# A change to a kernel

A Trainium2 kernel in Tile for eight cores. Each change is traced through the code before it is run; then its result is given, and at the end why.

## The inputs

From the reference program:

~~~python
kernel_name = 'mk_sandwich_d1_jaxref_r2_a9e720'
_drawn_inputs = setup_float32
def setup_float32(seed: int=0):
    np.random.seed(seed)
    _w = jnp.asarray
    def _L0_attn_setup():
        import jax, jax.numpy as jnp
        import numpy as np
        H = 16
        W = 128
        NEG = -1000000000.0
        key = jax.random.key(0)
        k1, k2 = jax.random.split(key)
        x = jax.random.normal(k1, (4, 2048, 512), dtype=jnp.float32)
        w_qkv = jax.random.normal(k2, (512, 1536), dtype=jnp.float32) * 0.02
        return {'x': x, 'w_qkv': w_qkv}
    _L0_attn_in = _L0_attn_setup()
    def _L0_ffn_setup():
        import jax, jax.numpy as jnp
        import numpy as np
        B, S, H, F, E = (8, 1024, 512, 2048, 8)
        INIT_LAMBDA = 0.2
        key = jax.random.key(0)
        ks = jax.random.split(key, 12)
        std = 0.02
        return {'hidden_states': jax.random.normal(ks[0], (B, S, H), jnp.float32), 'gate_w1': jax.random.normal(ks[1], (H, H), jnp.float32) * 0.01, 'gate_b1': jnp.zeros((H,), jnp.float32), 'gate_w2': jax.random.normal(ks[2], (E, H), jnp.float32) * 0.01, 'gate_b2': jnp.full((E,), INIT_LAMBDA, jnp.float32), 'W1': jax.random.normal(ks[3], (F, H), jnp.float32) * std, 'b1': jax.random.normal(ks[4], (F,), jnp.float32) * std, 'W2': jax.random.normal(ks[5], (H, F), jnp.float32) * std, 'b2': jax.random.normal(ks[6], (H,), jnp.float32) * std, 'TW1': jax.random.normal(ks[7], (E, F, H), jnp.float32) * std, 'Tb1': jax.random.normal(ks[8], (E, F), jnp.float32) * std, 'TW2': jax.random.normal(ks[9], (E, H, F), jnp.float32) * std, 'Tb2': jax.random.normal(ks[10], (E, H), jnp.float32) * std}
    _L0_ffn_in = _L0_ffn_setup()
    _d = {'L0_attn_x': _L0_attn_in['x'], 'L0_attn_w_qkv': _L0_attn_in['w_qkv'], 'L0_ffn_gate_w1': _L0_ffn_in['gate_w1'], 'L0_ffn_gate_b1': _L0_ffn_in['gate_b1'], 'L0_ffn_gate_w2': _L0_ffn_in['gate_w2'], 'L0_ffn_gate_b2': _L0_ffn_in['gate_b2'], 'L0_ffn_W1': _L0_ffn_in['W1'], 'L0_ffn_b1': _L0_ffn_in['b1'], 'L0_ffn_W2': _L0_ffn_in['W2'], 'L0_ffn_b2': _L0_ffn_in['b2'], 'L0_ffn_TW1': _L0_ffn_in['TW1'], 'L0_ffn_Tb1': _L0_ffn_in['Tb1'], 'L0_ffn_TW2': _L0_ffn_in['TW2'], 'L0_ffn_Tb2': _L0_ffn_in['Tb2']}
    _x0 = _d['L0_attn_x']
    _d['L0_attn_x'] = jax.random.normal(jax.random.fold_in(jax.random.key(0), 1), (4, 2048, 512), dtype=_x0.dtype)
    del _x0
    return _d
def setup_float32(seed=0):
    import zlib
    import numpy as np
    out = dict(_drawn_inputs(seed))
    spreads = {'L0_ffn_gate_b1': (0.0, 0.737), 'L0_ffn_gate_b2': (0.20000000298023224, 0.2)}
    factors = {'L0_ffn_gate_w1': 3.548, 'L0_ffn_Tb1': 4.153, 'L0_ffn_Tb2': 2.72}
    for name, (base, spread) in spreads.items():
        noise = np.random.default_rng([zlib.crc32(name.encode()), seed]).standard_normal(out[name].shape)
        drawn = base * np.exp(spread * noise) if base else spread * noise
        out[name] = jnp.asarray(drawn.astype(out[name].dtype))
    for name, factor in factors.items():
        out[name] = (out[name] * factor).astype(out[name].dtype)
    return out
def setup_inputs():
    return {k: jnp.asarray(v).astype(jnp.bfloat16) for k, v in setup_float32(0).items()}
~~~

## The kernel

This version passes the check below.

~~~python
from concourse import bass, mybir
from concourse.masks import make_identity
import concourse.tile as tile
BF = mybir.dt.bfloat16
F32 = mybir.dt.float32
ACT = mybir.ActivationFunctionType
ALU = mybir.AluOpType
AX = mybir.AxisListType
from concourse.libnrt import PhysicalAddress, get_dma_mask_from_physical, logical_to_physical_core_id
EPS = 1e-5
def phys_core(arm, rank):
    return logical_to_physical_core_id(arm.logical - arm.logical % 8 + rank, arm.node_id_4 & 1, trn_type="TRN2")
def input_shard_spec():
    c8 = ("core_a", "core_b", "hbm")
    return {
        "L0_attn_x": (("core_a", "core_b"), None, None),
        "L0_ffn_W1": (c8, None),
        "L0_ffn_W2": (None, c8),
        "L0_ffn_TW1": (None, c8, None),
        "L0_ffn_TW2": (None, None, c8),
    }
def kernel(tc, ins, outs):
    nc = tc.nc
    out = outs[0]
    x = ins["L0_attn_x"]
    P = 128
    SC = 32 ** -0.5
    ET = mybir.EngineType
    PE, AC, DV, PL = ET.PE, ET.Activation, ET.DVE, ET.Pool
    from contextlib import ExitStack
    with ExitStack() as es:
        pp = es.enter_context(tc.tile_pool(name="persist", bufs=1))
        big = es.enter_context(tc.tile_pool(name="big", bufs=2))
        sm = es.enter_context(tc.tile_pool(name="small", bufs=6))
        wk = es.enter_context(tc.tile_pool(name="work", bufs=2))
        W1r = pp.tile([P, 2, 8, 4, 128], BF, name="W1r")
        W2r = pp.tile([P, 2, 8, 512], BF, name="W2r")
        wq = W1r[:].rearrange("p a r k f -> p (a r k f)")[:, 0:6144].rearrange("p (k n) -> p k n", k=4)
        pst = ExitStack()
        psS = pst.enter_context(tc.tile_pool(name="psS", bufs=5, space=bass.MemoryType.PSUM))
        psM = pst.enter_context(tc.tile_pool(name="psM", bufs=3, space=bass.MemoryType.PSUM))
        pid = nc.sync.partition_id()
        half = pid % 2
        x1 = pp.tile([P, 9, 512], BF, name="x1")
        wv = ins["L0_attn_w_qkv"][:, :].rearrange("(k p) n -> p k n", p=P)
        for k in range(2):
            nc.scalar.dma_start(out=wq[:, k, 0:1024], in_=wv[:, k, 0:1024])
        for j in range(9):
            off = (half * (15 - 2 * j) + j) * 128
            nc.sync.dma_start(out=x1[:, j], in_=x[0, bass.ds(off, 128), :])
            if j == 2:
                for k in range(2, 4):
                    nc.sync.dma_start(out=wq[:, k, 0:1024], in_=wv[:, k, 0:1024])
            if j == 5:
                nc.sync.dma_start(out=wq[:, :, 1024:1536], in_=wv[:, :, 1024:1536])
        gw1T = pp.tile([P, 4, 512], BF, name="gw1T")
        nc.sync.dma_start_transpose(out=gw1T[:], in_=ins["L0_ffn_gate_w1"][:, :])
        w2n = pp.tile([8, 512], BF, name="w2n")
        nc.sync.dma_start(out=w2n[:], in_=ins["L0_ffn_gate_w2"][:, :])
        b2c = pp.tile([8, 1], BF, name="b2c")
        nc.sync.dma_start(out=b2c[:], in_=ins["L0_ffn_gate_b2"][:].rearrange("(p o) -> p o", o=1))
        bn = pp.tile([4, 128], BF, name="bn")
        nc.sync.dma_start(out=bn[:], in_=ins["L0_ffn_gate_b1"][:].rearrange("(a b) -> a b", b=128))
        tb1 = pp.tile([9, 2048], BF, name="tb1")
        nc.sync.dma_start(out=tb1[0:8], in_=ins["L0_ffn_Tb1"][:, :])
        nc.sync.dma_start(out=tb1[8:9], in_=ins["L0_ffn_b1"][:].rearrange("(a b) -> a b", a=1))
        tb2 = pp.tile([9, 512], BF, name="tb2")
        nc.sync.dma_start(out=tb2[0:8], in_=ins["L0_ffn_Tb2"][:, :])
        nc.sync.dma_start(out=tb2[8:9], in_=ins["L0_ffn_b2"][:].rearrange("(a b) -> a b", a=1))
        tw1 = big.tile([P, 16, 512], BF, tag="big", name="tw1")
        tw2 = big.tile([P, 32, 256], BF, tag="big", name="tw2")
        w1n = pp.tile([P, 2, 512], BF, name="w1n")
        w2m = pp.tile([P, 4, 256], BF, name="w2m")
        nc.sync.dma_start(out=w1n[:], in_=ins["L0_ffn_W1"][:, :].rearrange("(k p) n -> p k n", p=P))
        nc.sync.dma_start(out=w2m[:], in_=ins["L0_ffn_W2"][:, :].rearrange("(k p) n -> p k n", p=P))
        def LD(e):
            if e < 8:
                nc.sync.dma_start(out=tw1[16 * e:16 * e + 16], in_=ins["L0_ffn_TW1"][e].rearrange("(g f) h -> f g h", f=16))
            else:
                e -= 8
                nc.sync.dma_start(out=tw2[16 * e:16 * e + 16], in_=ins["L0_ffn_TW2"][e].rearrange("(g h) f -> h g f", h=16))
        ident = pp.tile([P, P], BF, name="ident")
        make_identity(nc, ident[:])
        nhalf = pp.tile([P, 1], F32, name="nhalf")
        nc.gpsimd.memset(nhalf[:], -0.5)
        onec = pp.tile([P, 1], F32, name="onec")
        nc.gpsimd.memset(onec[:], 1.0)
        gmask = pp.tile([P, 16], F32, name="gmask")
        ex8 = pp.tile([8, 8, 16], BF, name="ex8")
        w2rep = pp.tile([P, 4, P], BF, name="w2rep")
        gb1 = pp.tile([P, 4], F32, name="gb1")
        gb1n = pp.tile([P, 4], F32, name="gb1n")
        xh2T = pp.tile([P, 4, 1024], BF, name="xh2T")
        hp = pp.tile([P, 4, 5], F32, name="hp")
        hs = pp.tile([P, 4], BF, name="hs")
        hsf = pp.tile([P, 4], F32, name="hsf")
        hsall = pp.tile([P, 8, 4], BF, name="hsall")
        ri = pp.tile([P, 8, 16], F32, name="ri")
        idr = ident[:].unsqueeze(1).broadcast_to([P, 4, 128])
        def mm_tile(shape, dt):
            return psM.tile(shape, dt, tag="mm", name="mm")
        def prep_first(_):
            nc.vector.tensor_reduce(out=gmask[:], in_=ident[:].rearrange("p (e f) -> p f e", f=16), axis=AX.X, op=ALU.add)
            nc.vector.tensor_copy(out=ex8[:], in_=ident[0:8, 0:8].unsqueeze(2).broadcast_to([8, 8, 16]))
        def prep_misc():
            e8 = ex8[:].rearrange("p a b -> p (a b)")
            pw = mm_tile([P, 4, 128], F32)
            for ob in range(4):
                nc.tensor.matmul(pw[:, ob], w2n[:, ob * 128:(ob + 1) * 128], e8, start=True, stop=True)
            nc.vector.tensor_scalar_mul(out=w2rep[:], in0=pw[:], scalar1=1.0 / 2048)
            pb = mm_tile([P, 4], BF)
            nc.tensor.transpose(pb[:], bn[:], ident[0:4, 0:4])
            nc.vector.tensor_copy(out=gb1[:], in_=pb[:])
            nc.vector.tensor_scalar_mul(out=gb1n[:], in0=gb1[:], scalar1=-1.0)
            for o, cn in enumerate((384.0, 512.0, 0.0, 128.0)):
                nc.vector.tensor_scalar_mul(out=hp[:, o, 2:3], in0=gb1[:, o:o + 1], scalar1=cn)
        def ln_stats(src):
            st = sm.tile([P, 6], F32, tag="bnst", name="bnst")
            nc.vector.bn_stats(out=st[:], in_=src)
            return ln_rest(st[:])
        def ln_rest(st):
            ag = sm.tile([P, 2], F32, tag="bnag", name="bnag")
            nc.vector.bn_aggr(out=ag[:], in_=st)
            ve = sm.tile([P, 1], F32, tag="ve", name="ve")
            nc.vector.tensor_scalar_add(out=ve[:], in0=ag[:, 1:2], scalar1=EPS)
            rs = sm.tile([P, 1], F32, tag="rs", name="rs")
            nc.gpsimd.tensor_tensor(out=rs[:], in0=ve[:], in1=nhalf[:, 0:1], op=ALU.pow)
            return ag[:, 0:1], rs[:]
        def ln_apply(dst, src, m, rs, eng=nc.vector):
            eng.tensor_scalar(out=dst, in0=src, scalar1=m, scalar2=rs, op0=ALU.subtract, op1=ALU.mult)
        def WU(n):
            wt = mm_tile([P, 4, 128], F32)
            for _ in range(n):
                nc.tensor.matmul(wt[:], ident[:], idr, start=True, stop=True)
        with tc.tile_pool(name="attn", bufs=1) as pa, tc.manual_schedule(engines={PE, AC, DV, PL, ET.SP}):
            QT = pa.tile([P, 4, 1024], BF, name="QT")
            KT = pa.tile([P, 4, 1280], BF, name="KT")
            V = pa.tile([P, 10, 16, 33], BF, name="V")
            nc.gpsimd.memset(V[:, 1:10, :, 32:33], 1.0)
            xT = [pa.tile([P, 4, 384], BF, name=f"xT{c}") for c in range(3)]
            xh = {}
            blk = {}
            dmy = sm.tile([1, 8], F32, tag="dmy", name="dmy")
            st1 = {}
            def As(w):
                st1[w] = ln_stats(x1[:, w])
            def Ap(w):
                xh[w] = wk.tile([P, 512], BF, tag="xh", bufs=5, name="xh")
                ln_apply(xh[w][:], x1[:, w], *st1[w], eng=nc.gpsimd if w >= 6 else nc.vector)
            def T(w):
                c, i = divmod(w, 3)
                if c:
                    nc.sync.dma_start_transpose(out=xT[c][:, :, i * 128:(i + 1) * 128], in_=xh[w][:])
                    return
                pt = mm_tile([P, 4, 128], BF)
                for k in range(4):
                    nc.tensor.transpose(pt[:, k], xh[w][:, k * 128:(k + 1) * 128], ident[:])
                nc.scalar.copy(out=xT[c][:, :, i * 128:(i + 1) * 128], in_=pt[:])
            def QK(c, g, which):
                dst, col = ((QT, 0), (KT, 512))[which]
                n = 384 if (c < 2 or which) else 256
                ps = mm_tile([P, 512], F32)
                for k in range(4):
                    nc.tensor.matmul(ps[:, :n], wq[:, k, col + g * 128:col + (g + 1) * 128], xT[c][:, k, :n], start=(k == 0), stop=(k == 3))
                e = nc.scalar.copy if (c == 0 and which) else nc.vector.tensor_copy
                o = c * 384 + which * 128
                e(out=dst[:, g, o:o + n], in_=ps[:, :n])
            def VV(w):
                c, i = divmod(w, 3)
                ps = mm_tile([P, 512], F32)
                for k in range(4):
                    nc.tensor.matmul(ps[:], xT[c][:, k, i * 128:(i + 1) * 128], wq[:, k, 1024:1536], start=(k == 0), stop=(k == 3))
                (nc.scalar.copy if w < 3 else nc.vector.tensor_copy)(out=V[:, w + 1, :, 0:32], in_=ps[:].rearrange("p (h e) -> p h e", e=32))
            def s_tiles():
                t = [psS.tile([P, 512], F32, tag="sc", name="sc") for _ in range(4)]
                return t, [pa.tile([P, 1024], BF, tag="PT", bufs=22, name="PT") for _ in range(2)]
            def s_exp(ps, pt):
                for r, a in enumerate(ps):
                    nc.scalar.activation(out=pt[r // 2][:, (r % 2) * 512:(r % 2) * 512 + 512], in_=a[:], func=ACT.Exp, scale=SC)
            def D1(w, gp):
                q0 = max(w - 1, 0)
                ps, pt = s_tiles()
                for gg in range(2):
                    for r in range(4):
                        g, o = gp * 2 + gg, (r % 2) * 512 + gg * 256
                        nc.tensor.matmul(ps[r][:, gg * 256:gg * 256 + 256], KT[r * 32:r * 32 + 32, g, (w + 1) * 128:(w + 2) * 128], QT[r * 32:r * 32 + 32, g, q0 * 128:q0 * 128 + 256], start=True, stop=True)
                        for q in range(2):
                            blk[(w, q0 + q, g * 4 + r)] = pt[r // 2][:, o + q * 128:o + (q + 1) * 128]
                s_exp(ps, pt)
            def D2(w, n):
                ps, pt = s_tiles()
                for g in range(4):
                    for r in range(4):
                        o = (r % 2) * 512 + g * 128
                        nc.tensor.matmul(ps[r][:, g * 128:g * 128 + 128], KT[r * 32:r * 32 + 32, g, (w + 1) * 128:(w + 2) * 128], QT[r * 32:r * 32 + 32, g, n * 128:(n + 1) * 128], start=True, stop=True)
                        blk[(w, n, g * 4 + r)] = pt[r // 2][:, o:o + 128]
                s_exp(ps, pt)
            att = {}
            xh2 = {}
            def PV(n, hf):
                ks = [w for w in (n - 1, n, n + 1) if w >= 0]
                if hf == 0:
                    att[n] = wk.tile([P, 512], BF, tag="att", bufs=3, name="att")
                ps = mm_tile([P, 8, 33], F32)
                for hh in range(8):
                    h = hf * 8 + hh
                    for w in ks:
                        nc.tensor.matmul(ps[:, hh], blk[(w, n, h)], V[:, w + 1, h], start=(w == ks[0]), stop=(w == ks[-1]))
                norm(n, hf, ps)
            def norm(n, hf, ps):
                r = ri[:, n, hf * 8:hf * 8 + 8]
                nc.vector.reciprocal(out=r, in_=ps[:, :, 32])
                nc.vector.tensor_tensor(out=att[n][:, hf * 256:(hf + 1) * 256].rearrange("p (h e) -> p h e", e=32), in0=ps[:, :, 0:32], in1=r.unsqueeze(2).broadcast_to([P, 8, 32]), op=ALU.mult)
            st2 = {}
            def L1(n):
                st2[n] = ln_stats(att[n][:])
            half_st = {}
            def LH(n, hf):
                if hf == 0:
                    half_st[n] = sm.tile([P, 2, 6], F32, tag="bnst2", name="bnst2")
                nc.vector.bn_stats(out=half_st[n][:, hf], in_=att[n][:, hf * 256:(hf + 1) * 256])
                if hf == 1:
                    st2[n] = ln_rest(half_st[n][:])
            def L2(n):
                y = wk.tile([P, 512], BF, tag="y", name="y")
                ln_apply(y[:], att[n][:], *st2[n], eng=nc.gpsimd if n < 4 else nc.vector)
                (nc.gpsimd if n < 6 else nc.vector).tensor_tensor(out=x1[:, n], in0=x1[:, n], in1=y[:], op=ALU.add)
                if n >= 6:
                    st2[n] = ln_stats(x1[:, n])
            def LS(n):
                st2[n] = ln_stats(x1[:, n])
            def L3(n):
                xh2[n] = wk.tile([P, 512], BF, tag="xh2", bufs=4, name="xh2")
                ln_apply(xh2[n][:], x1[:, n], *st2[n])
            def T3(n):
                if n < 5:
                    nc.sync.dma_start_transpose(out=xh2T[:, :, n * 128:(n + 1) * 128], in_=xh2[n][:])
                    return
                if n == 7:
                    for e, k0 in ((nc.scalar.copy, 0), (nc.vector.tensor_copy, 2)):
                        pt = mm_tile([P, 2, 128], BF)
                        for k in range(2):
                            nc.tensor.transpose(pt[:, k], xh2[n][:, (k0 + k) * 128:(k0 + k + 1) * 128], ident[:])
                        e(out=xh2T[:, k0:k0 + 2, n * 128:(n + 1) * 128], in_=pt[:])
                    return
                pt = mm_tile([P, 4, 128], BF)
                for k in range(4):
                    nc.tensor.transpose(pt[:, k], xh2[n][:, k * 128:(k + 1) * 128], ident[:])
                nc.scalar.copy(out=xh2T[:, :, n * 128:(n + 1) * 128], in_=pt[:])
            cnt = pp.tile([P, 1], F32, name="cnt")
            okn = pp.tile([1, 1], mybir.dt.int32, name="okn")
            pfl = []
            def FL(k):
                if k == 0:
                    t1 = wk.tile([P, 128], F32, tag="fl", bufs=2, name="fl")
                    t2 = wk.tile([P, 128], F32, tag="fl", bufs=2, name="fl")
                    rr = ri[:].rearrange("p n h -> p (n h)")
                    nc.vector.tensor_scalar(out=t1[:], in0=rr, scalar1=1e-20, scalar2=None, op0=ALU.is_ge)
                    nc.vector.scalar_tensor_tensor(out=t2[:], in0=rr, scalar=1e20, in1=t1[:], op0=ALU.is_le, op1=ALU.mult, accum_out=cnt[:])
                elif k == 1:
                    pfl.append(mm_tile([1, 1], F32))
                    nc.tensor.matmul(pfl[0][:], cnt[:], onec[:], start=True, stop=True)
                else:
                    nc.vector.tensor_copy(out=okn[:], in_=pfl[0][:])
            def HS(_):
                nc.vector.tensor_reduce(out=hsf[:], in_=hp[:, :, 0:4], axis=AX.X, op=ALU.add)
            gcol = (0, 1, 3, 4)
            def G(c, o):
                t0, n = ((0, 384), (384, 256), (640, 256), (896, 128))[c]
                ps = mm_tile([P, 384], F32)
                for k in range(4):
                    nc.tensor.matmul(ps[:, :n], gw1T[:, k, o * 128:(o + 1) * 128], xh2T[:, k, t0:t0 + n], start=(k == 0), stop=(k == 3))
                gj = wk.tile([P, 384], BF, tag="gj", name="gj")
                if (c == 0 and o < 2) or (c == 3 and o % 2):
                    nc.vector.tensor_scalar(out=gj[:, :n], in0=ps[:, :n], scalar1=gb1n[:, o:o + 1], scalar2=0.0, op0=ALU.max, op1=ALU.add, accum_out=hp[:, o, gcol[c]:gcol[c] + 1])
                else:
                    nc.scalar.activation(out=gj[:, :n], in_=ps[:, :n], func=ACT.Relu, bias=gb1[:, o:o + 1], accum_out=hp[:, o, gcol[c]:gcol[c] + 1])
            def DG(w):
                nc.scalar.activation(out=dmy[:], in_=gb1[0:1, 0:1].broadcast_to([1, 8]), func=ACT.Gelu_apprx_tanh)
            env = dict(As=As, Ap=Ap, L1=L1, LH=LH, HS=HS, FL=FL, WU=WU, PMa=prep_first, L2=L2, L3=L3, LS=LS, DG=DG, T=T, QK=QK, VV=VV, D1=D1, D2=D2, PV=PV, T3=T3, G=G, LD=LD, PM=prep_misc)
            def run(text):
                for tok in text.split():
                    name, *a = tok.split(":")
                    if name == "QKb":
                        c, g = map(int, a)
                        QK(c, g, 0)
                        QK(c, g, 1)
                    else:
                        env[name](*map(int, a))
            def slow():
                for n in range(8):
                    off = (half * (15 - 2 * n) + n) * 128
                    nc.sync.dma_start(out=x1[:, n], in_=x[0, bass.ds(off, 128), :])
                nc.vector.tensor_copy(out=KT[:, :, 0:128], in_=KT[:, :, 128:256])
                nc.gpsimd.memset(V[:, 0], 0.0)
                nc.gpsimd.memset(hp[:, :, 0:4], 0.0)
                hq = pp.tile([P, 4], F32, name="hq")
                at = pp.tile([P, 512], BF, name="at")
                xo = pp.tile([P, 512], BF, name="xo")
                qg = pp.tile([P, 128], BF, name="qg")
                kg = pp.tile([P, 384], BF, name="kg")
                with tc.For_i(0, 8) as n:
                    with tc.For_i(0, 4) as g:
                        po = mm_tile([P, 4, 33], F32)
                        nc.vector.tensor_copy(out=qg[:], in_=QT[:, bass.ds(g, 1), bass.ds(n * 128, 128)].rearrange("p a t -> p (a t)"))
                        nc.vector.tensor_copy(out=kg[:], in_=KT[:, bass.ds(g, 1), bass.ds(n * 128, 384)].rearrange("p a t -> p (a t)"))
                        for r in range(4):
                            ps = psS.tile([P, 384], F32, tag="sc", name="ssc")
                            nc.tensor.matmul(ps[:], qg[r * 32:r * 32 + 32], kg[r * 32:r * 32 + 32], start=True, stop=True)
                            mx = sm.tile([P, 1], F32, tag="mx", name="mx")
                            nc.vector.tensor_reduce(out=mx[:], in_=ps[:], axis=AX.X, op=ALU.max)
                            nm = sm.tile([P, 1], F32, tag="nm", name="nm")
                            nc.vector.tensor_scalar_mul(out=nm[:], in0=mx[:], scalar1=-SC)
                            e = pa.tile([P, 1024], BF, tag="PT", bufs=22, name="e")
                            nc.scalar.activation(out=e[:, 0:384], in_=ps[:], func=ACT.Exp, scale=SC, bias=nm[:])
                            pt = mm_tile([P, 3, 128], BF)
                            for i in range(3):
                                nc.tensor.transpose(pt[:, i], e[:, i * 128:(i + 1) * 128], ident[:])
                            eT = pa.tile([P, 1024], BF, tag="PT", bufs=22, name="eT")
                            nc.vector.tensor_copy(out=eT[:, 0:384], in_=pt[:].rearrange("p a b -> p (a b)"))
                            for i in range(3):
                                nc.tensor.matmul(po[:, r], eT[:, i * 128:(i + 1) * 128], V[:, bass.ds(n + i, 1), bass.ds(g * 4 + r, 1)], start=(i == 0), stop=(i == 2))
                        rc = sm.tile([P, 4], F32, tag="rc", name="rc")
                        nc.vector.reciprocal(out=rc[:], in_=po[:, :, 32])
                        nc.vector.tensor_tensor(out=at[:, bass.ds(g * 128, 128)].rearrange("p (h e) -> p h e", e=32), in0=po[:, :, 0:32], in1=rc[:].unsqueeze(2).broadcast_to([P, 4, 32]), op=ALU.mult)
                    xn = x1[:, bass.ds(n, 1)].rearrange("p a f -> p (a f)")
                    m, rs = ln_stats(at[:])
                    ln_apply(xo[:], at[:], m, rs)
                    nc.vector.tensor_tensor(out=xn, in0=xn, in1=xo[:], op=ALU.add)
                    m, rs = ln_stats(xn)
                    ln_apply(xo[:], xn, m, rs)
                    pt = mm_tile([P, 4, 128], BF)
                    for k in range(4):
                        nc.tensor.transpose(pt[:, k], xo[:, k * 128:(k + 1) * 128], ident[:])
                    nc.vector.tensor_copy(out=xh2T[:, :, bass.ds(n * 128, 128)], in_=pt[:])
                with tc.For_i(0, 7) as n:
                    for o in range(4):
                        ps = mm_tile([P, 128], F32)
                        for k in range(4):
                            nc.tensor.matmul(ps[:], gw1T[:, k, o * 128:(o + 1) * 128], xh2T[:, k, bass.ds(n * 128, 128)], start=(k == 0), stop=(k == 3))
                        gj = wk.tile([P, 384], BF, tag="gj", name="gj")
                        nc.scalar.activation(out=gj[:, 0:128], in_=ps[:], func=ACT.Relu, bias=gb1[:, o:o + 1], accum_out=hq[:, o:o + 1])
                    nc.vector.tensor_tensor(out=hp[:, :, 0], in0=hp[:, :, 0], in1=hq[:], op=ALU.add)
                for o in (1, 3):
                    nc.vector.tensor_scalar_mul(out=hp[:, o, 2:3], in0=gb1[:, o:o + 1], scalar1=128.0)
            run("""
            PMa:0 As:0 As:1 Ap:0 WU:17 T:0 WU:3 As:2 Ap:1 T:1 WU:3 Ap:2 T:2 WU:4 QKb:0:0 QKb:0:1 As:3
            D1:0:0 As:4 QKb:0:2 Ap:3 QKb:0:3 T:3
            D1:0:1 Ap:4 As:5 VV:0 T:4
            D1:1:0 VV:1 Ap:5 T:5 As:6 Ap:6
            D1:1:1 VV:2 QK:1:0:0 As:7 Ap:7 QK:1:1:0
            D2:1:2 QK:1:2:0 QK:1:3:0 PV:0:0 As:8 Ap:8
            D1:2:0 PV:0:1 QK:1:0:1 L1:0 T:6 T:7 T:8
            D1:2:1 QK:1:1:1 L2:0 QK:1:2:1 PM LD:0 LD:1
            D2:2:3 PV:1:0 PV:1:1 QK:1:3:1 LS:0 LD:2 LD:3
            D1:3:0 L1:1 VV:3
            D1:3:1 L3:0 L2:1 VV:4 T3:0 LD:4 LD:5
            D2:3:4 PV:2:0 PV:2:1 LS:1 LD:6
            D1:4:0 L1:2 QK:2:0:0 L3:1 VV:5
            D1:4:1 L2:2 QK:2:1:0 QK:2:2:0 T3:1 LD:7 LD:8
            D2:4:5 PV:3:0 PV:3:1 LS:2 QK:2:3:0
            D1:5:0 L1:3 QK:2:0:1 L3:2 QK:2:1:1 T3:2 LD:9 LD:10
            D1:5:1 L2:3 QK:2:2:1 VV:6
            D2:5:6 PV:4:0 PV:4:1 LS:3
            D1:6:0 L1:4 QK:2:3:1 VV:7 L3:3 T3:3 LD:11 LD:12
            D1:6:1 L2:4 VV:8 G:0:0
            D1:7:0 LS:4 PV:5:0 PV:5:1
            D1:7:1 L1:5 PV:6:0 L3:4 T3:4 LD:13 LD:14 LD:15 G:0:1
            D2:6:7 L2:5 PV:6:1 L1:6
            D2:8:7 LS:5 L2:6 G:0:2 G:0:3 PV:7:0 LH:7:0 PV:7:1 LH:7:1 L3:5 L3:6 G:1:0 G:1:1 G:1:2 T3:5 T3:6 G:1:3 L2:7 FL:0 G:2:0 G:2:1 G:2:2
            FL:1 L3:7 FL:2 T3:7 G:2:3
            """)
            okv = nc.values_load(okn[:], min_val=0, max_val=16384)
            with tc.If(okv < 16384, preferred_fallthrough_block=False):
                slow()
            HS(0)
            for o in range(4):
                G(3, o)
            nc.vector.tensor_tensor(out=hs[:], in0=hsf[:], in1=hp[:, :, 4], op=ALU.add)
            DG(0)
        pst.close()
        with tc.tile_pool(name="ffn", bufs=1) as pf, tc.tile_pool(name="psF", bufs=8, space=bass.MemoryType.PSUM, reuse_waits="tile") as psF:
            stage = pf.tile([P, 8, 8, 512], BF, name="stage")
            def f_tile(shape, dt=F32):
                return psF.tile(shape, dt, tag="f", name="f")
            def s_buf(i):
                return stage[:, 4 + i].rearrange("p (b t) (k f) -> p b t k f", t=2, k=4)
            with tc.collective(replica_groups=[list(range(8))], shared_outs=[hsall[:], W1r[:], W2r[:]], sems=5) as cc:
                s = cc.sems
                inc = cc.remote_dma_broadcast_einops(hsall[:], hs[:], remote_sem=s[0], repeat="R p f -> S p R f")
                cc.wait_inc(s[0], inc, acquire=[hsall[:]])
                def m_tile(wt, fb, u, warm=0):
                    hbs = [(u * 2 + i, f_tile([P, 4, 128])) for i in range(2)]
                    for hb, ps in hbs:
                        lhs = w1n[:, fb, hb * 128:(hb + 1) * 128] if wt == 0 else w2m[:, hb, fb * 128:(fb + 1) * 128]
                        for _ in range(warm):
                            nc.tensor.matmul(ps[:], lhs, idr, start=True, stop=True)
                        warm = 0
                        nc.tensor.matmul(ps[:], lhs, idr, start=True, stop=False)
                    return hbs
                def m_add(wt, fb, hbs, S):
                    for hb, ps in hbs:
                        for q in range(8):
                            lhs = tw1[:, fb * 8 + q, hb * 128:(hb + 1) * 128] if wt == 0 else tw2[:, hb * 8 + q, fb * 128:(fb + 1) * 128]
                            nc.tensor.matmul(ps[:, :, q * 16:(q + 1) * 16], lhs, G[:], start=False, stop=(q == 7))
                        (nc.vector.tensor_copy if hb == 1 else nc.scalar.copy)(out=S[:, :, 0, hb], in_=ps[:])
                        nc.vector.tensor_copy(out=S[:, :, 1, hb], in_=S[:, :, 0, hb])
                def m_send(wt, fb, S):
                    dst = (W1r[:, fb].rearrange("p r k f -> p r (k f)"), W2r[:, fb])[wt]
                    sem = s[1 + wt * 2 + fb]
                    inc = cc.remote_dma_broadcast_einops(dst, S.rearrange("p b t k f -> p (b t) (k f)"), remote_sem=sem, rearrange="R P S F -> S P R F")
                    cc.wait_inc(sem, inc, acquire=[dst])
                with tc.manual_schedule(engines={PE, AC, DV}):
                    pg = f_tile([P, 4])
                    t00 = [m_tile(0, 0, u) for u in range(2)]
                    t01 = [m_tile(0, 1, 0, warm=0)]
                    nc.tensor.matmul(pg[:], ex8[:].rearrange("p a b -> p (a b)"), b2c[:].broadcast_to([8, 4]), start=True, stop=False)
                    hv = hsall[:].rearrange("p (b t) o -> p t o b", t=2)
                    for t in range(2):
                        for ob in range(4):
                            nc.tensor.matmul(pg[:], w2rep[:, ob], hv[:, t, ob], start=False, stop=(t == 1 and ob == 3))
                    G = pp.tile([P, 4, 16], BF, name="G")
                    nc.vector.tensor_tensor(out=G[:], in0=gmask[:].unsqueeze(1).broadcast_to([P, 4, 16]), in1=pg[:].unsqueeze(2).broadcast_to([P, 4, 16]), op=ALU.mult)
                    go = pp.tile([9, P], BF, name="go")
                    nc.gpsimd.memset(go[:], 1.0)
                    vb = nc.vector.partition_id() // 2
                    S00 = s_buf(0)
                    for hbs in t00:
                        m_add(0, 0, hbs, S00)
                    m_send(0, 0, S00)
                    pg8 = f_tile([8, 4])
                    nc.tensor.matmul(pg8[:], ident[0:8, 0:8], b2c[:].broadcast_to([8, 4]), start=True, stop=False)
                    for t in range(2):
                        for ob in range(4):
                            nc.tensor.matmul(pg8[:], w2rep[:, ob].rearrange("p (e f) -> p f e", f=16)[:, 0], hv[:, t, ob], start=False, stop=(t == 1 and ob == 3))
                    g8 = pp.tile([8, 4], F32, name="g8")
                    nc.vector.tensor_copy(out=g8[:], in_=pg8[:])
                    nc.vector.tensor_copy(out=go[0:8, :], in_=g8[:, bass.ds(vb, 1)].broadcast_to([8, P]))
                    t01.append(m_tile(0, 1, 1))
                    S01 = s_buf(1)
                    for hbs in t01:
                        m_add(0, 1, hbs, S01)
                    m_send(0, 1, S01)
                    pmb = f_tile([P, 16])
                    for fb in range(16):
                        nc.tensor.matmul(pmb[:, fb:fb + 1], tb1[:, fb * 128:(fb + 1) * 128], go[:, 0:1], start=True, stop=True)
                    mb1 = pp.tile([P, 16], F32, name="mb1")
                    nc.vector.tensor_copy(out=mb1[:], in_=pmb[:])
                    t10 = [m_tile(1, 0, u) for u in range(2)]
                    S10 = s_buf(2)
                    for hbs in t10:
                        m_add(1, 0, hbs, S10)
                    m_send(1, 0, S10)
                    pb2 = f_tile([P, 512])
                    nc.tensor.matmul(pb2[:], go[:], tb2[:], start=True, stop=True)
                    mb2 = pp.tile([P, 512], BF, name="mb2")
                    t11 = [m_tile(1, 1, u) for u in range(2)]
                    S11 = s_buf(3)
                    for hbs in t11:
                        m_add(1, 1, hbs, S11)
                    m_send(1, 1, S11)
                    nc.vector.tensor_copy(out=mb2[:], in_=pb2[:])
            with tc.collective(replica_groups=[list(range(8))], shared_outs=[stage[:]], sems=8) as cc, tc.manual_schedule(engines={PE}):
                s = cc.sems
                uT = [big.tile([P, 16, 512], BF, tag="big", name="uT") for _ in range(2)]
                for fb in range(2):
                    for c in range(2):
                        for R in range(8):
                            ps = f_tile([P, 512])
                            for k in range(4):
                                nc.tensor.matmul(ps[:], W1r[:, fb, R, k], xh2T[:, k, c * 512:(c + 1) * 512], start=(k == 0), stop=(k == 3))
                            nc.scalar.activation(out=uT[c][:, fb * 8 + R], in_=ps[:], func=ACT.Gelu_apprx_tanh, bias=mb1[:, R * 2 + fb:R * 2 + fb + 1])
                for j in range(8):
                    c, t = divmod(j, 4)
                    lhs = [(uT[c][:, fb * 8 + R, t * 128:(t + 1) * 128], fb, R) for fb in range(2) for R in range(8)]
                    y = wk.tile([P, 512], BF, tag="y", name="y")
                    if j < 7:
                        ps = f_tile([P, 512])
                        for i, (l, fb, R) in enumerate(lhs):
                            nc.tensor.matmul(ps[:], l, W2r[:, fb, R], start=(i == 0), stop=(i == 15))
                        z = wk.tile([P, 512], F32, tag="z", name="z")
                        nc.vector.tensor_tensor(out=z[:], in0=ps[:], in1=mb2[:], op=ALU.add)
                        m, rs = ln_stats(z[:])
                        ln_apply(y[:], z[:], m, rs)
                    else:
                        st = sm.tile([P, 2, 6], F32, tag="bnst2", name="bnst2")
                        zz = []
                        for hf in range(2):
                            cs = slice(hf * 256, hf * 256 + 256)
                            ps = f_tile([P, 256])
                            nc.tensor.matmul(ps[:], go[:], tb2[:, cs], start=True, stop=False)
                            for i, (l, fb, R) in enumerate(lhs):
                                nc.tensor.matmul(ps[:], l, W2r[:, fb, R, cs], start=False, stop=(i == 15))
                            nc.vector.bn_stats(out=st[:, hf], in_=ps[:])
                            zz.append((cs, ps))
                        m, rs = ln_rest(st[:])
                        for cs, ps in zz:
                            ln_apply(y[:, cs], ps[:], m, rs)
                    ot = stage[:, j, 0]
                    nc.vector.tensor_tensor(out=ot, in0=x1[:, j], in1=y[:], op=ALU.add)
                    for arm in tc.SwitchCoreId([mybir.EngineType.Pool, mybir.EngineType.SP], n=256):
                        rank = arm.logical % 8
                        src = phys_core(arm, rank)
                        dst = phys_core(arm, 0)
                        pa = PhysicalAddress.from_phys(dst)
                        if rank:
                            cc.remote_dma(stage[:, j, rank], ot, remote_sem=s[j], pid=pa.pnc, routing_id=pa.rid, dma_engine_mask=get_dma_mask_from_physical(src, dst))
                        else:
                            if j == 0:
                                cc.wait_entry_barrier(synchronizes=[])
                            n = sum(bin(get_dma_mask_from_physical(phys_core(arm, r), dst)).count("1") for r in range(1, 8))
                            cc.wait_inc(s[j], n, acquire=[stage[:, j]])
                            for t2 in range(2):
                                jj = 15 - j if t2 else j
                                nc.sync.dma_start(out=out[:, jj * 128:(jj + 1) * 128, :].rearrange("b p f -> p b f"), in_=stage[:, j].rearrange("p (b t) f -> p t b f", t=2)[:, t2])
~~~

## The check

Each version is built for the chip and then run in the instruction-level simulator with its race detector on. The run must end, and the outputs must be finite and agree with the reference within bounds. A version can fail by a data race, a semaphore race, a deadlock, NaN or inf, wrong values, a read of memory that it has not written, or a refusal by the build. The simulator fills memory that was never written with NaN and refuses most reads of bytes that still belong to an earlier tile. Tile gives a tile its slot at its first write; tiles of one tag take their slots in the order in which the code first writes them, while other ready work may be reordered; a deadlock over slots is found when the kernel is built.

## Change 1, to the kernel above

~~~diff
--- before.py
+++ after.py
@@ -91,10 +91,12 @@
         gb1 = pp.tile([P, 4], F32, name="gb1")
         gb1n = pp.tile([P, 4], F32, name="gb1n")
         xh2T = pp.tile([P, 4, 1024], BF, name="xh2T")
-        hp = pp.tile([P, 4, 5], F32, name="hp")
-        hs = pp.tile([P, 4], BF, name="hs")
+        hp = pp.tile([P, 4, 6], F32, name="hp")
+        hs = pp.tile([P, 2, 4], BF, name="hs")
         hsf = pp.tile([P, 4], F32, name="hsf")
-        hsall = pp.tile([P, 8, 4], BF, name="hsall")
+        st7 = pp.tile([P, 2], F32, name="st7")
+        rs7 = pp.tile([P, 1], F32, name="rs7")
+        hsall = pp.tile([P, 8, 8], BF, name="hsall")
         ri = pp.tile([P, 8, 16], F32, name="ri")
         idr = ident[:].unsqueeze(1).broadcast_to([P, 4, 128])
         def mm_tile(shape, dt):
@@ -113,17 +115,17 @@
             nc.vector.tensor_copy(out=gb1[:], in_=pb[:])
             nc.vector.tensor_scalar_mul(out=gb1n[:], in0=gb1[:], scalar1=-1.0)
             for o, cn in enumerate((384.0, 512.0, 0.0, 128.0)):
-                nc.vector.tensor_scalar_mul(out=hp[:, o, 2:3], in0=gb1[:, o:o + 1], scalar1=cn)
-        def ln_stats(src):
+                nc.vector.tensor_scalar_mul(out=hp[:, o, 5:6], in0=gb1[:, o:o + 1], scalar1=cn)
+        def ln_stats(src, *to):
             st = sm.tile([P, 6], F32, tag="bnst", name="bnst")
             nc.vector.bn_stats(out=st[:], in_=src)
-            return ln_rest(st[:])
-        def ln_rest(st):
-            ag = sm.tile([P, 2], F32, tag="bnag", name="bnag")
+            return ln_rest(st[:], *to)
+        def ln_rest(st, ag=None, rs=None):
+            ag = ag or sm.tile([P, 2], F32, tag="bnag", name="bnag")
             nc.vector.bn_aggr(out=ag[:], in_=st)
             ve = sm.tile([P, 1], F32, tag="ve", name="ve")
             nc.vector.tensor_scalar_add(out=ve[:], in0=ag[:, 1:2], scalar1=EPS)
-            rs = sm.tile([P, 1], F32, tag="rs", name="rs")
+            rs = rs or sm.tile([P, 1], F32, tag="rs", name="rs")
             nc.gpsimd.tensor_tensor(out=rs[:], in0=ve[:], in1=nhalf[:, 0:1], op=ALU.pow)
             return ag[:, 0:1], rs[:]
         def ln_apply(dst, src, m, rs, eng=nc.vector):
@@ -225,10 +227,8 @@
                 y = wk.tile([P, 512], BF, tag="y", name="y")
                 ln_apply(y[:], att[n][:], *st2[n], eng=nc.gpsimd if n < 4 else nc.vector)
                 (nc.gpsimd if n < 6 else nc.vector).tensor_tensor(out=x1[:, n], in0=x1[:, n], in1=y[:], op=ALU.add)
-                if n >= 6:
-                    st2[n] = ln_stats(x1[:, n])
             def LS(n):
-                st2[n] = ln_stats(x1[:, n])
+                st2[n] = ln_stats(x1[:, n], *((st7, rs7) if n == 7 else ()))
             def L3(n):
                 xh2[n] = wk.tile([P, 512], BF, tag="xh2", bufs=4, name="xh2")
                 ln_apply(xh2[n][:], x1[:, n], *st2[n])
@@ -263,18 +263,20 @@
                 else:
                     nc.vector.tensor_copy(out=okn[:], in_=pfl[0][:])
             def HS(_):
-                nc.vector.tensor_reduce(out=hsf[:], in_=hp[:, :, 0:4], axis=AX.X, op=ALU.add)
-            gcol = (0, 1, 3, 4)
+                nc.vector.tensor_reduce(out=hsf[:], in_=hp[:, :, 0:6], axis=AX.X, op=ALU.add)
+                nc.vector.tensor_copy(out=hs[:, 0], in_=hsf[:])
             def G(c, o):
-                t0, n = ((0, 384), (384, 256), (640, 256), (896, 128))[c]
+                t0, n = ((0, 384), (384, 256), (640, 128), (768, 128), (896, 128))[c]
                 ps = mm_tile([P, 384], F32)
                 for k in range(4):
                     nc.tensor.matmul(ps[:, :n], gw1T[:, k, o * 128:(o + 1) * 128], xh2T[:, k, t0:t0 + n], start=(k == 0), stop=(k == 3))
                 gj = wk.tile([P, 384], BF, tag="gj", name="gj")
-                if (c == 0 and o < 2) or (c == 3 and o % 2):
-                    nc.vector.tensor_scalar(out=gj[:, :n], in0=ps[:, :n], scalar1=gb1n[:, o:o + 1], scalar2=0.0, op0=ALU.max, op1=ALU.add, accum_out=hp[:, o, gcol[c]:gcol[c] + 1])
-                else:
-                    nc.scalar.activation(out=gj[:, :n], in_=ps[:, :n], func=ACT.Relu, bias=gb1[:, o:o + 1], accum_out=hp[:, o, gcol[c]:gcol[c] + 1])
+                acc = hp[:, o, c:c + 1] if c < 4 else hs[:, 1, o:o + 1]
+                with nc.allow_low_precision(reason="hs is sent in bf16"):
+                    if (c == 0 and o < 2) or (c == 4 and o % 2):
+                        nc.vector.tensor_scalar(out=gj[:, :n], in0=ps[:, :n], scalar1=gb1n[:, o:o + 1], scalar2=0.0, op0=ALU.max, op1=ALU.add, accum_out=acc)
+                    else:
+                        nc.scalar.activation(out=gj[:, :n], in_=ps[:, :n], func=ACT.Relu, bias=gb1[:, o:o + 1], accum_out=acc)
             def DG(w):
                 nc.scalar.activation(out=dmy[:], in_=gb1[0:1, 0:1].broadcast_to([1, 8]), func=ACT.Gelu_apprx_tanh)
             env = dict(As=As, Ap=Ap, L1=L1, LH=LH, HS=HS, FL=FL, WU=WU, PMa=prep_first, L2=L2, L3=L3, LS=LS, DG=DG, T=T, QK=QK, VV=VV, D1=D1, D2=D2, PV=PV, T3=T3, G=G, LD=LD, PM=prep_misc)
@@ -293,7 +295,7 @@
                     nc.sync.dma_start(out=x1[:, n], in_=x[0, bass.ds(off, 128), :])
                 nc.vector.tensor_copy(out=KT[:, :, 0:128], in_=KT[:, :, 128:256])
                 nc.gpsimd.memset(V[:, 0], 0.0)
-                nc.gpsimd.memset(hp[:, :, 0:4], 0.0)
+                nc.gpsimd.memset(hp[:, :, 0:5], 0.0)
                 hq = pp.tile([P, 4], F32, name="hq")
                 at = pp.tile([P, 512], BF, name="at")
                 xo = pp.tile([P, 512], BF, name="xo")
@@ -327,13 +329,13 @@
                     m, rs = ln_stats(at[:])
                     ln_apply(xo[:], at[:], m, rs)
                     nc.vector.tensor_tensor(out=xn, in0=xn, in1=xo[:], op=ALU.add)
-                    m, rs = ln_stats(xn)
+                    m, rs = ln_stats(xn, st7, rs7)
                     ln_apply(xo[:], xn, m, rs)
                     pt = mm_tile([P, 4, 128], BF)
                     for k in range(4):
                         nc.tensor.transpose(pt[:, k], xo[:, k * 128:(k + 1) * 128], ident[:])
                     nc.vector.tensor_copy(out=xh2T[:, :, bass.ds(n * 128, 128)], in_=pt[:])
-                with tc.For_i(0, 7) as n:
+                with tc.For_i(0, 6) as n:
                     for o in range(4):
                         ps = mm_tile([P, 128], F32)
                         for k in range(4):
@@ -341,8 +343,8 @@
                         gj = wk.tile([P, 384], BF, tag="gj", name="gj")
                         nc.scalar.activation(out=gj[:, 0:128], in_=ps[:], func=ACT.Relu, bias=gb1[:, o:o + 1], accum_out=hq[:, o:o + 1])
                     nc.vector.tensor_tensor(out=hp[:, :, 0], in0=hp[:, :, 0], in1=hq[:], op=ALU.add)
-                for o in (1, 3):
-                    nc.vector.tensor_scalar_mul(out=hp[:, o, 2:3], in0=gb1[:, o:o + 1], scalar1=128.0)
+                for o in range(4):
+                    nc.vector.tensor_scalar_mul(out=hp[:, o, 5:6], in0=gb1[:, o:o + 1], scalar1=128.0 * (o % 2))
             run("""
             PMa:0 As:0 As:1 Ap:0 WU:17 T:0 WU:3 As:2 Ap:1 T:1 WU:3 Ap:2 T:2 WU:4 QKb:0:0 QKb:0:1 As:3
             D1:0:0 As:4 QKb:0:2 Ap:3 QKb:0:3 T:3
@@ -367,16 +369,14 @@
             D1:7:0 LS:4 PV:5:0 PV:5:1
             D1:7:1 L1:5 PV:6:0 L3:4 T3:4 LD:13 LD:14 LD:15 G:0:1
             D2:6:7 L2:5 PV:6:1 L1:6
-            D2:8:7 LS:5 L2:6 G:0:2 G:0:3 PV:7:0 LH:7:0 PV:7:1 LH:7:1 L3:5 L3:6 G:1:0 G:1:1 G:1:2 T3:5 T3:6 G:1:3 L2:7 FL:0 G:2:0 G:2:1 G:2:2
-            FL:1 L3:7 FL:2 T3:7 G:2:3
+            D2:8:7 LS:5 L2:6 G:0:2 G:0:3 PV:7:0 LH:7:0 PV:7:1 LH:7:1 G:1:0 G:1:1 FL:0 L3:5 LS:6 G:1:2 FL:1 G:1:3 L2:7 FL:2 T3:5 L3:6 LS:7 G:2:0 T3:6 G:2:1 G:2:2 G:2:3
             """)
             okv = nc.values_load(okn[:], min_val=0, max_val=16384)
             with tc.If(okv < 16384, preferred_fallthrough_block=False):
                 slow()
-            HS(0)
-            for o in range(4):
-                G(3, o)
-            nc.vector.tensor_tensor(out=hs[:], in0=hsf[:], in1=hp[:, :, 4], op=ALU.add)
+            run("""
+            L3:7 G:3:0 G:3:1 T3:7 G:3:2 G:3:3 HS:0 G:4:0 G:4:1 G:4:2 G:4:3
+            """)
             DG(0)
         pst.close()
         with tc.tile_pool(name="ffn", bufs=1) as pf, tc.tile_pool(name="psF", bufs=8, space=bass.MemoryType.PSUM, reuse_waits="tile") as psF:
@@ -387,7 +387,7 @@
                 return stage[:, 4 + i].rearrange("p (b t) (k f) -> p b t k f", t=2, k=4)
             with tc.collective(replica_groups=[list(range(8))], shared_outs=[hsall[:], W1r[:], W2r[:]], sems=5) as cc:
                 s = cc.sems
-                inc = cc.remote_dma_broadcast_einops(hsall[:], hs[:], remote_sem=s[0], repeat="R p f -> S p R f")
+                inc = cc.remote_dma_broadcast_einops(hsall[:], hs[:].rearrange("p s o -> p (s o)"), remote_sem=s[0], repeat="R p f -> S p R f")
                 cc.wait_inc(s[0], inc, acquire=[hsall[:]])
                 def m_tile(wt, fb, u, warm=0):
                     hbs = [(u * 2 + i, f_tile([P, 4, 128])) for i in range(2)]
@@ -416,11 +416,13 @@
                     t01 = [m_tile(0, 1, 0, warm=0)]
                     nc.tensor.matmul(pg[:], ex8[:].rearrange("p a b -> p (a b)"), b2c[:].broadcast_to([8, 4]), start=True, stop=False)
                     hv = hsall[:].rearrange("p (b t) o -> p t o b", t=2)
-                    for t in range(2):
-                        for ob in range(4):
-                            nc.tensor.matmul(pg[:], w2rep[:, ob], hv[:, t, ob], start=False, stop=(t == 1 and ob == 3))
+                    for ob in range(4):
+                        for i in range(4):
+                            nc.tensor.matmul(pg[:], w2rep[:, ob], hv[:, i // 2, (i % 2) * 4 + ob], start=False, stop=(ob == 3 and i == 3))
                     G = pp.tile([P, 4, 16], BF, name="G")
                     nc.vector.tensor_tensor(out=G[:], in0=gmask[:].unsqueeze(1).broadcast_to([P, 4, 16]), in1=pg[:].unsqueeze(2).broadcast_to([P, 4, 16]), op=ALU.mult)
+                    gb = pp.tile([P, 4], BF, name="gb")
+                    nc.vector.tensor_copy(out=gb[:], in_=pg[:])
                     go = pp.tile([9, P], BF, name="go")
                     nc.gpsimd.memset(go[:], 1.0)
                     vb = nc.vector.partition_id() // 2
@@ -429,10 +431,7 @@
                         m_add(0, 0, hbs, S00)
                     m_send(0, 0, S00)
                     pg8 = f_tile([8, 4])
-                    nc.tensor.matmul(pg8[:], ident[0:8, 0:8], b2c[:].broadcast_to([8, 4]), start=True, stop=False)
-                    for t in range(2):
-                        for ob in range(4):
-                            nc.tensor.matmul(pg8[:], w2rep[:, ob].rearrange("p (e f) -> p f e", f=16)[:, 0], hv[:, t, ob], start=False, stop=(t == 1 and ob == 3))
+                    nc.tensor.matmul(pg8[:], ident[:].rearrange("p (e f) -> p f e", f=16)[:, 0], gb[:], start=True, stop=True)
                     g8 = pp.tile([8, 4], F32, name="g8")
                     nc.vector.tensor_copy(out=g8[:], in_=pg8[:])
                     nc.vector.tensor_copy(out=go[0:8, :], in_=g8[:, bass.ds(vb, 1)].broadcast_to([8, P]))
~~~

### Trace

1. The diff, hunk by hunk.
- Tiles: `hp` grows to [P,4,6], `hs` to [P,2,4], `hsall` to [P,8,8]; `st7` and `rs7` are new.
- `prep_misc`: the constant moves from `hp` column 2 to column 5.
- `ln_stats`/`ln_rest`: optional destination tiles are added.
- `L2`/`LS`: `L2` no longer computes statistics for n >= 6; `LS(7)` writes `st7` and `rs7`.
- `HS`/`G`: the reduce covers `hp[:, :, 0:6]` and a copy fills `hs[:, 0]`. `G` has five chunks; `gcol` goes; chunk 4 accumulates into `hs[:, 1, o]`.
- `slow`: memset 0:5, `st7`/`rs7`, loop of 6, constant in column 5.
- Token text: the tail is reordered, and tile 7's L3, T3 and G follow the `If`.
- Gate: `hs` is sent flattened, sixteen matmuls go into `pg`, `gb` is new, `pg8` is one matmul.

2. New tiles and growth. The persistent growth is tens of bytes per partition, so no space sum is needed. `ag = ag or sm.tile(...)` takes the given tile when one is passed; the printed lines do not show how a tile behaves in a truth test.

3. Statistics. Does every `L3(n)` have its `st2[n]` from x1 after the addition? For n = 5 the text has L2:5, LS:5, L3:5. For n = 6 it has L2:6, LS:6, L3:6. For n = 7 it has L2:7, LS:7, then L3:7 after the `If`. `st2[7]` names `st7[:, 0:1]` and `rs7`, which `slow` rewrites on every trip, its last trip being n = 7. Both branches therefore leave tile 7's statistics in those bytes, and x1[:, 7] is also updated in both.

4. Chunks against transposes. Chunk 0 covers tokens 0–383 (tiles 0–2), chunk 1 covers 384–639 (tiles 3, 4), chunk 2 covers 640–767 (tile 5), chunk 3 covers 768–895 (tile 6) and chunk 4 covers 896–1023 (tile 7). G:1:0 follows T3:4; G:2:0 follows T3:5; G:3:0 follows T3:6; G:4:0 follows T3:7. No chunk reads `xh2T` before its tile's transpose is issued, and Tile adds the waits for these dependencies.

5. PSUM slots. Can FL:1 hold a `mm` slot and block the order? The pool has three slots. After FL:1 takes one, G:1:3 takes another, and FL:2 on Vector releases the first. Ahead of FL:2 on Vector stands L2:7, which waits on `att[7]` statistics and GpSimd's pow, neither of which needs a later `mm` tile. T3:5 comes after FL:2. No cycle forms there.

6. `xh2` has four buffers. L3:5, L3:6 and L3:7 follow L3:4; each earlier tile is read by a T3 issued before the slot is needed again. The rotation reaches L3:7 with older transposes already in the text. The work closes.

7. Correction constants. `max(ps, -gb1)` equals relu(ps + gb1) − gb1, so each Vector-evaluated token needs one gb1 added. In the fast path o = 0 has 384 (chunk 0), o = 1 has 384 + 128, o = 2 has 0 and o = 3 has 128 (chunk 4). The tuple (384, 512, 0, 128) matches. In `slow` only chunk 4 is left on Vector, for odd o, and `128.0 * (o % 2)` matches. The loop of 6 covers tiles 0–5; does tile 6 get lost? G:3 runs after the `If` on both paths and covers it, overwriting column 3. The sum is consistent.

8. Low-precision accumulation. Chunk 4 has a bf16 `accum_out` in SBUF, written by ScalarE for even o and VectorE for odd o, inside `allow_low_precision`. Each writes its own 2-byte element at a 2-byte multiple. The Trainium skill's SBUF page requires a start that is a multiple of the element size, which holds.

9. Who writes each byte that `HS` reads? The reader is `in_=hp[:, :, 0:6]`, six columns for each o. The writers in the fast path are as follows.
- `acc = hp[:, o, c:c + 1] if c < 4` gives columns 0, 1, 2 and 3, from G:0 to G:3.
- `hp[:, o, 5:6]` in `prep_misc` gives column 5.
- For c = 4 the accumulator is `hs[:, 1, o:o + 1]`, so nothing goes to column 4.

Does another line fill column 4? The only memset of `hp` is `nc.gpsimd.memset(hp[:, :, 0:5], 0.0)`, inside `slow()`. The allocation itself writes nothing.

10. Is `slow` taken? `FL` counts entries of `ri`, [P, 128], lying between 1e-20 and 1e20, and sums over 128 partitions. With ordinary softmax denominators all 16384 entries count, so `okv < 16384` is false. The inputs are normal draws with 0.02-scale weights after a layer norm, so the exponent sums stay far inside the limits. The branch is skipped and `hp[:, 0:4, 4]` has never been written when HS:0 reads it.

11. The effect. `tensor_reduce` adds columns 0 to 5 for each o. The never-written column holds the simulator's NaN fill, so `hsf` is NaN for all four o on all 128 partitions. The copy puts it in `hs[:, 0]`, the broadcast in `hsall`, and the `pg` matmuls carry it to `G` and to the outputs. `hp` is a single persistent tile in a one-buffer pool, so no schedule changes this.

12. The remaining gate code. `hsall` viewed as `p t o b` is [P,2,8,4]; index `(i % 2) * 4 + ob` at i = 0 gives slot 0, at i = 1 slot 4, and at ob = 3, i = 3 it gives t = 1, o = 7. All are in bounds, and 16 matmuls close the group opened by the bias matmul. `pg8` uses identity columns 0, 16, …, 112 as a [128,8] stationary operand, picking one `gb` row per expert; `gb` is written from `pg` beforehand. The DMA payload is 8 bf16 for each partition and matches `hsall`. These lines hold.

13. Weighing. One fault is certain on every schedule: HS:0 sums column 4 of `hp`, which has no writer unless `slow` runs. It is met at the read itself, and the NaN in the later values is its consequence. The forecast is a failure at the read of never-written memory, with NaN as the nearest alternative label.

Verdict before the run: it reads memory that it has not written, or goes out of bounds (chance of passing: 3 in 100).

### Result

The version read memory that it had not written, or went out of bounds.

~~~text
concourse.bass_interp.WorkerFailure: Worker process crashed during simulation: 1 (exit code 1), 2 (exit code 1), 3 (exit code 1), 4 (exit code 1), 5 (exit code 1), 6 (exit code 1), 7 (exit code 1), 8 (exit code 1)
Worker 1 raised RuntimeError: Attempt to read data for sbuf tensor hp_166 (id: 28) accessed memory that's partially uninitialized
(The other workers' errors are in this exception's `raised`, and on stderr.)
~~~

## Trying a fix

Step 9 found this fault: the message's `hp_166` is the tile `hp`, and its "partially uninitialized" part is column 4, unwritten while `slow` is skipped. The repair here gives that column zero before `HS`; a memset beside the allocation serves both branches.

~~~diff
--- before.py
+++ after.py
@@ -93,4 +93,5 @@
         xh2T = pp.tile([P, 4, 1024], BF, name="xh2T")
         hp = pp.tile([P, 4, 6], F32, name="hp")
+        nc.gpsimd.memset(hp[:, :, 4:5], 0.0)
         hs = pp.tile([P, 2, 4], BF, name="hs")
         hsf = pp.tile([P, 4], F32, name="hsf")
~~~

All six columns that `HS` sums now have a writer, and column 4 adds zero. The memset uses no further space; Tile orders it before `HS` and before the memset in `slow`, and no accumulator touches those bytes. What remains is a second fault behind the read: the bf16 accumulators in `hs`, or the gate matmuls and `pg8`. Their indices and sums were recounted and agree, so a pass is likely. Chance of passing: 87 in 100.

The patched version passed the check.

The run confirms that column 4 was the only unwritten memory the check met: with it zeroed, the kernel ends with outputs in bounds (the patched version was not run on a chip). The patch cures the fault and gives up nothing of the change. It keeps a column that only ever adds zero. The constant could instead move to column 4, in `prep_misc` and `slow()`, with `hp` and the reduction narrowed to five columns.

## Why change 1 failed

The deciding rule is that never-written memory may as a rule not be read; it comes from the check and the message. Before the change, `gcol = (0, 1, 3, 4)` had chunk 3 fill column 4, and the constant sat in column 2. `HS` read only 0:4, and column 4 was added later.

A chip would be harmed too (not run): by the code, whatever bytes lie in column 4 enter `hsf`, `hs` and the gate.

The trace in hindsight. The forecast was right. Step 9 decided it by listing a writer for each column that `HS` reads, and finding none for column 4 outside `slow()`.

Step 11 is false as an account of the run: "The never-written column holds the simulator's NaN fill, so `hsf` is NaN". The message shows the read itself refused, so no NaN reached `hs`, `G` or an output. Step 13 repeats the error in "the NaN in the later values is its consequence".

Step 2's "tens of bytes" recounts, before padding, to 16 + 8 + 64 + 8 + 4 + 8 = 108 bytes per partition, which is harmless.

Step 10 estimated from the inputs that `slow()` is skipped. The result bears this out, since its memset would have filled column 4. Step 2 also left open the truth test in `ag or sm.tile(...)`; the patched version keeps that line and passes.

To carry over. When a change renumbers the columns of an accumulator tile and widens a reduction over it, list the writer of every column the reduction reads on each path that can be taken, and count a memset inside a branch only for the path that enters the branch.
